# A change to a kernel

A Trainium2 kernel in raw Bass for eight cores. Each change is traced through the code before it is run; then its result is given, and at the end why.

## The inputs

The reference program's inputs, by name, type and shape, before any split over the cores:

~~~text
L0_attn_u: float32 [2, 1024, 128]
L0_attn_in_proj_w: float32 [776, 128]
L0_attn_conv1d_w: float32 [512, 1, 7]
L0_attn_conv1d_b: float32 [512]
L0_attn_dt_bias: float32 [4]
L0_attn_A_log: float32 [4]
L0_attn_D_w: float32 [4, 256]
L0_attn_D_b: float32 [4]
L0_attn_rms_w: float32 [256]
L0_attn_outproj_w: float32 [128, 256]
L0_ffn_ln1_w: float32 [4, 128]
L0_ffn_ln2_w: float32 [4, 128]
L0_ffn_wq: float32 [4, 128, 1024]
L0_ffn_wk: float32 [4, 128, 256]
L0_ffn_wv: float32 [4, 128, 256]
L0_ffn_wo: float32 [4, 1024, 128]
L0_ffn_wr: float32 [4, 128, 8]
L0_ffn_wg: float32 [4, 8, 128, 256]
L0_ffn_wu: float32 [4, 8, 128, 256]
L0_ffn_wd: float32 [4, 8, 256, 128]
~~~

## The kernel

This version passes the check below. Parts that the changes do not touch are left out, as marked.

~~~python
from contextlib import ExitStack
import numpy as np
import concourse.bass as bass
from concourse import mybir
F32 = mybir.dt.float32
F32R = mybir.dt.float32r
BF16 = mybir.dt.bfloat16
U32 = mybir.dt.uint32
ALU = mybir.AluOpType
ACT = mybir.ActivationFunctionType
AX = mybir.AxisListType
CORES = 8
P = 128
BATCH, SEQ, DM = 2, 1024, 128
SHARE = CORES // BATCH
OWN = SEQ // SHARE
OT = OWN // P
NT = SEQ // P
CW = 512
NCH = SEQ // CW
CT = CW // P
SH, SP, SN = 4, 64, 64
DI = SH * SP
TAPS = 7
PAD = TAPS // 2
CONV_ORDER = [0, 3, 1, 2]
CONV_PE = [3, 2]
RMS_EPS = 1e-5
NCHUNK = NT
NV = 2 * NCHUNK
LAYERS, NH, NKV, HD, FF, NE = 4, 16, 4, 64, 256, 8
LAST = LAYERS - 1
REP = NH // NKV
QW = REP * HD
WQKV = QW + P
WLAY = 2 + NE + NKV * HD
THETA, EPS = 10000.0, 1e-5
CLIP = 100.0
ROT = HD // 2
R_PROB, R_STAGE = 4, 3
LAG_RECIP, LAG_T, LAG_SPREAD, LAG_PV, LAG_O, LAG_DOWN = 1, 3, 3, 5, 6, 2
QUADS = [
# ... lines 43 to 46 left out
QUADS_LAST = [(0, 0), (1, 0), (0, 1), (1, 1), (2, 0), (2, 1), (3, 1), (3, 0)]
FIRST_HALVES = 2
OWN_QUERIES = {3: (0, 1), 4: (0,), 5: (1,)}
QUERY_SLOTS = 3
BLOCKS = list(dict.fromkeys((g, qt // CT) for g, qt in QUADS))
QKV_GROUPS = [(l, g) for l in range(LAST) for g, _ in BLOCKS] + [(LAST, g) for g in range(NKV)]
START = 71
GAP_LAST, GAP_HALVES, GAP_MOE = 12, 13, 16
POSITIONS = {
# ... lines 56 to 72 left out
POSITIONS_LAST = {
# ... lines 74 to 84 left out
POSITIONS_FIRST = {
# ... lines 86 to 94 left out
    def put(main=None):
        slots.append({"main": main, "side": None, "norm": None, "qk_split": None, "gu_split": None})
# ... lines 97 to 122 left out
    def stand(k, field, what):
        assert slots[k][field] is None, (k, field, slots[k][field], what)
        slots[k][field] = what
# ... lines 126 to 142 left out
SLOTS, LAGS = make_schedule()
NS = len(SLOTS)
def numbered(what):
    found = [(k, what(s)) for k, s in enumerate(SLOTS) if what(s) is not None]
    return {thing: n for n, (_, thing) in enumerate(found)}, [k for k, _ in found]
def of_kind(field, kind):
    return lambda s: s[field] if s[field] and s[field][0] == kind else None
UNIT, UNIT_SLOT = numbered(of_kind("main", "unit"))
GU, GU_SLOT = numbered(of_kind("main", "gu"))
SIDE, SIDE_SLOT = numbered(lambda s: s["side"])
ITEM, ITEM_SLOT = numbered(of_kind("side", "qk"))
WO, WO_SLOT = numbered(of_kind("side", "wo"))
ROUTER, ROUTER_SLOT = numbered(of_kind("side", "rt"))
VALUES, _ = numbered(of_kind("side", "v"))
NORM, NORM_SLOT = numbered(lambda s: s["norm"])
GU_SPLIT, GU_SPLIT_SLOT = numbered(lambda s: s["gu_split"])
QK_SPLIT, QK_SPLIT_SLOT = numbered(lambda s: s["qk_split"])
UNITS, GUS, ITEMS = list(UNIT), list(GU), list(ITEM)
CHUNKS = [(n, part) for n, u in enumerate(UNITS) for part in range(2 if u[6] > CT else 1)]
CHUNK = {c: n for n, c in enumerate(CHUNKS)}
def last_chunk(n):
    return CHUNK.get((n, 1), CHUNK[n, 0])
def place_scores():
    used, places = [-1] * 4, []
    for n, u in enumerate(UNITS):
        sets = [(b,) for b in range(4)] if u[6] <= CT else [(0, 1), (2, 3)]
        banks = min(sets, key=lambda bs: (max(used[b] for b in bs), bs))
        places.append((banks[0], max(used[b] for b in banks)))
        for b in banks:
            used[b] = n
    return places
SCORES = place_scores()
def first_unit(l):
    return sum(u[1] < l for u in UNITS)
def first_gu(l):
    return sum(m[1] < l for m in GUS)
def out_of(n):
    _, l, g, qt, *_ = UNITS[n]
    return WO["wo", l, g, qt // CT if l < LAST else 0]
def tail(events, at, lag):
    return events[at - lag] if 0 <= at - lag < NS else None
def main_at(k, kind):
    m = SLOTS[k]["main"] if 0 <= k < NS else None
    return m if m and m[0] == kind else None
def side_at(k):
    return SLOTS[k]["side"] if 0 <= k < NS else None
def norm_at(k):
    return SLOTS[k]["norm"] if 0 <= k < NS else None
def items_at(k, stage):
    return [ev for ev in ITEMS if ITEM_SLOT[ITEM[ev]] + LAGS[ev][stage] == k]
def tiles_of(l, w, c):
    return OT if l == LAST and w == 1 else CT
def expert_width(l):
    return OWN if l == LAST else CW
def own_cols(what):
    halves = OWN_QUERIES[what]
    return slice(halves[0] * P, (halves[-1] + 1) * P)
def item_width(what):
    return 2 * P * len(OWN_QUERIES[what]) if what in OWN_QUERIES else CW
def query_slot(l, g, c):
    return g % 2 if l == LAST else (l * len(BLOCKS) + BLOCKS.index((g, c))) % QUERY_SLOTS
def qkv_of(ev):
    _, l, g, _, c = ev
    return l * len(BLOCKS) + (g if l == LAST else BLOCKS.index((g, c)))
def block_of(n):
    _, l, g, qt, *_ = UNITS[n]
    return ((l, g) if l == LAST else (l, BLOCKS.index((g, qt // CT)))), query_slot(l, g, qt // CT)
def scores_before(ev):
    _, l, g, what, c = ev
    if what == 0:
        done = [n for n, u in enumerate(UNITS) if u[1] < l and u[2] == g]
    else:
        block = (l, g) if l == LAST else (l, BLOCKS.index((g, c)))
        done = [n for n in range(len(UNITS)) if block_of(n)[0] < block and block_of(n)[1] == query_slot(l, g, c)]
    return done[-1] + 1 if done else 0
def build(nc, u_tok, u_feat, w_in, conv_w, w_scan_out, rope, rope_own, mask_own, select_own, w_attn, w_o, w_layer,
          w_gate_up, w_down, out):
    with ExitStack() as ctx:
        def sb(name, shape, dt=F32):
            return ctx.enter_context(nc.sbuf_tensor(name, shape, dt))
        def sem(name):
            return ctx.enter_context(nc.semaphore(name))
# ... lines 225 to 263 left out
        R_ROW = 32
# ... lines 265 to 276 left out
        ARENA = 23040
        arena = sb("arena", [P, ARENA])
        at = [0]
        def cut(*dims, new=False):
            if new:
                at[0] = 0
            n = int(np.prod(dims))
            v = arena[:, at[0]:at[0] + n]
            at[0] += n
            assert at[0] <= ARENA, at[0]
            if len(dims) == 2:
                v = v.rearrange("p (a b) -> p a b", b=dims[1])
            if len(dims) == 3:
                v = v.rearrange("p (a b c) -> p a b c", b=dims[1], c=dims[2])
            if len(dims) == 5:
                v = v.rearrange("p (a b c d e) -> p a b c d e", b=dims[1], c=dims[2], d=dims[3], e=dims[4])
            return v
# ... lines 294 to 300 left out
        SCAN_END = at[0]
        wd = cut(NE, 2 * DM)
        w_stage = cut(R_STAGE, 2 * FF)
        sg = prob[:, 0].rearrange("p (a b) -> p a b", b=CW)
        a_t = prob[:, 1:3].rearrange("p s (f n) -> p s f n", f=2)
        y_sb = prob[:, 3].rearrange("p (s t d) -> p s t d", s=2, d=DM)
        SEQP = SEQ + 2 * PAD
        proj = cut(4, SEQP, new=True)
        xbT = cut(3, SEQ)
        c_pad = cut(SEQ + 2)
        xb = cut(NT, DI + P)
        gates = cut(NT, DI)
        unT = cut(2, SEQ)
        state = cut(DI)
        aged = cut(2, DI)
        wsm = cut(4 * P + DI + 3 * SH)
        scan_w = cut(2 * DM + 2 * SH + 4 * TAPS + 4 + 2 + 20 + SH + NV)
        tri = cut(2, P)
        ones = cut(P)
# ... lines 320 to 325 left out
        dt_s = cut(NV, SH)
        a_dt = cut(NV, SH)
        ncum = cut(NV, SH)
        cum2 = cut(2, NV * SH)
        exp_e = cut(NV, SH)
        exp_w = cut(NV, SH)
        exp_t = cut(NCHUNK, SH)
        d_t = cut(NT, SH)
        exp_a = cut(2 * SH)
        assert at[0] <= SCAN_END, (at[0], SCAN_END)
        taps_of = unT.rearrange("p a b -> p (a b)")
        diag = {j: taps_of[:, n * TAPS * P:(n + 1) * TAPS * P].rearrange("p (k n) -> p k n", n=P)
                for n, j in enumerate(CONV_PE)}
        y = xbT.rearrange("p a b -> p (a b)")[:, 0:NT * DI].rearrange("p (t d) -> p t d", d=DI)
        flat = proj.rearrange("p a b -> p (a b)")
        dec = flat[:, 0:1024].rearrange("p (r h t) -> p r h t", r=2, h=SH)
        mix = flat[:, 1024:2048].rearrange("p (r h t) -> p r h t", r=2, h=SH)
        xdt = flat[:, 2048:3072].rearrange("p (r u d) -> p r u d", r=2, u=2)
        xw = flat[:, 3072:4096].rearrange("p (r u d) -> p r u d", r=2, u=2)
# ... lines 345 to 352 left out
        cb = scan_w[:, 292:296]
# ... lines 354 to 357 left out
        ps_s = ctx.enter_context(nc.psum_tensor("ps_s", [P, 2, 2 * CW], F32))
        ps_t = ctx.enter_context(nc.psum_tensor("ps_t", [P, 2, CW], F32))
        ps_o = ctx.enter_context(nc.psum_tensor("ps_o", [P, 2, CW], F32))
        def bank(i):
            if i < 4:
                return ps_s[:, i // 2, (i % 2) * CW:(i % 2 + 1) * CW]
            return (ps_t if i < 6 else ps_o)[:, i % 2, :]
        side_bank = bank(7)
        def head_rows(j):
            return ps_o[:, 0, j % 2 * 2 * P:(j % 2 + 1) * 2 * P].rearrange("p (a n) -> p a n", a=2)
        ps_scores = ps_s[:, :, :].rearrange("p a b -> p (a b)")
        def scores_of(n, lo, hi):
            return ps_scores[:, SCORES[n][0] * CW + lo:SCORES[n][0] * CW + hi]
        s_const = sem("s_const")
        s_cstep = sem("s_cstep")
# ... lines 373 to 395 left out
        s_rlo = sem("s_rlo")
        s_heads = sem("s_heads")
        s_coef = sem("s_coef")
        s_tr = sem("s_tr")
        s_tra = sem("s_tra")
        s_trd = sem("s_trd")
        s_dd = sem("s_dd")
        s_skip = sem("s_skip")
        s_yi = sem("s_yi")
        s_xdt = sem("s_xdt")
        s_xw = sem("s_xw")
        s_aged = sem("s_aged")
        s_eg = sem("s_eg")
        s_dec = sem("s_dec")
        s_mix = sem("s_mix")
        s_y = sem("s_y")
        s_st = sem("s_st")
        s_yr = sem("s_yr")
        s_z = sem("s_z")
# ... lines 415 to 419 left out
        s_so = sem("s_so")
# ... lines 421 to 469 left out
        s_yw = sem("s_yw")
        s_ya = sem("s_ya")
        s_fin = sem("s_fin")
        s_out = sem("s_out")
        block = ctx.enter_context(nc.Block())
        def scan_unit(v):
            c, d = v // 2, v % 2
            return c, d, c if d == 0 else NT - 1 - c
        def c_cols(t, d):
            return c_pad[d * SN:(d + 1) * SN, t * P + 2 * d:t * P + 2 * d + P]
        def tiles_done(p):
            return slice(CT - 1 - p, CT + 1 + p, 2 * p + 1)
        conv_dve = [(0, 0, CW), (0, CW, CW), (1, 0, CW), (1, CW, CW), (2, 0, CW), (2, 3 * OWN, OWN)]
        conv_pe = [(3, 0, CW), (3, CW, CW), (2, CW, OWN)]
        unt_banks, so_banks = (3, 0, 1, 0), (2, 3, 2, 3)
        def heads(v):
            return v.rearrange("p (h e) -> p h e", h=SH)
        def item_of(buffer, ev):
            _, _, _, what, _ = ev
            place = buffer[:, ITEM[ev] % 2, 0:item_width(what)]
            return place.rearrange("p (a n) -> p a n", a=2) if what in OWN_QUERIES else place
        def item_table(ev, own, full):
            _, _, _, what, c = ev
            if what in OWN_QUERIES:
                return own[:, own_cols(what)].unsqueeze(1).to_broadcast([P, 2, item_width(what) // 2])
            return full[:, c * CW:(c + 1) * CW]
        def times_cosine(engine, ev):
            return engine.tensor_tensor(item_of(ra, ev), item_of(q_sb, ev), item_table(ev, cos_own, cos_t), ALU.mult)
        def times_sine(engine, ev):
            return engine.tensor_tensor(item_of(rb, ev), item_of(rb, ev), item_table(ev, sin_own, sin_t), ALU.mult)
        def high_parts(ev):
            _, l, g, what, c = ev
            b = query_slot(l, g, c)
            if what == 0:
                return [(k_hi[:, g, c * CW:(c + 1) * CW], lambda v: v)]
            top, bottom = slice(0, HD), slice(HD, P)
            if what not in OWN_QUERIES:
                return [(qs[rows, b, 2 * (what - 1) + h, :], lambda v, rows=rows: v[rows])
                        for h, rows in enumerate((top, bottom))]
            return [(qs[rows, b, 2 * pair + h, own_cols(what)], lambda v, rows=rows, pair=pair: v[rows, pair, :])
                    for h, rows in enumerate((top, bottom)) for pair in range(2)]
        def stream(l, w):
            return x_own if (l, w) == (LAST, 1) else x
        def clips_before(l, w, c):
            return NORM[l, w, c] - NCH
        N_RV = 13
        N_VAR = NT
        @block.sync
        def _(sp):
            sp.dma_start(wsm[:, 0:4 * P], w_in[:, 0:4 * P]).then_inc(s_in, 16)
            sp.dma_start(hT[:, 0:CW], u_feat[:, 0:CW]).then_inc(s_in, 16)
            sp.dma_start(hT[:, CW:SEQ], u_feat[:, CW:SEQ]).then_inc(s_in1, 16)
            sp.dma_start(scan_w[:, 264:], conv_w).then_inc(s_in2, 16)
            sp.dma_start(wsm[:, 4 * P:], w_in[:, 4 * P:]).then_inc(s_in2, 16)
            sp.dma_start(scan_w[:, 0:264], w_scan_out).then_inc(s_in2, 16)
            sp.dma_start(x[:, :, :], u_tok).then_inc(s_u, 16)
            sp.dma_start(cos_t[:, :], rope[0]).then_inc(s_u, 16)
            sp.dma_start(sin_t[:, :], rope[1]).then_inc(s_u, 16)
            sp.dma_start(select[:, :, :], select_own).then_inc(s_own, 16)
            sp.dma_start(cos_own[:, :], rope_own[0]).then_inc(s_own, 16)
            sp.dma_start(sin_own[:, :], rope_own[1]).then_inc(s_own, 16)
            for n, part in enumerate(mask_parts):
                sp.dma_start(part, mask_own[:, n * OWN:(n + 1) * OWN]).then_inc(s_own, 16)
            def load_qkv(i):
                l, g = QKV_GROUPS[i]
                sp.dma_start(wqkv[:, i % 2, :], w_attn[l * NKV + g]).then_inc(s_wqkv[i % 2], 16)
            def load_wo(n):
                _, l, g, _ = list(WO)[n]
                sp.dma_start(wo[:, n % 2, :, :], w_o[l * NKV + g]).then_inc(s_wo[n % 2], 16)
            def load_layer(l):
                sp.dma_start(wlay[:, l % 2, :], w_layer[l]).then_inc(s_wl[l % 2], 16)
            def load_expert(j):
                sp.dma_start(w_stage[:, j % R_STAGE, :], w_gate_up[j // (NCH * NE) * NE + j % NE])\
                    .then_inc(s_we[j % R_STAGE], 16)
            def load_down(l):
                sp.dma_start(wd[:, :, :], w_down[l]).then_inc(s_wd, 16)
            for i in range(2):
                load_qkv(i)
                load_wo(i)
                load_layer(i)
            load_down(0)
            for j in range(R_STAGE):
                load_expert(j)
            for k in range(NS):
                ev = side_at(k - 1)
                if ev and ev[0] == "qk":
                    i, w = ITEM[ev], item_width(ev[3])
                    sp.wait_ge(s_sf, SIDE[ev] + 1)
                    for n in range(P // ROT):
                        to, fr = slice(n * ROT, (n + 1) * ROT), slice((n ^ 1) * ROT, ((n ^ 1) + 1) * ROT)
                        sp.dma_start(rb[to, i % 2, 0:w], q_sb[fr, i % 2, 0:w]).then_inc(s_swap[i % 2], 16)
                i = SLOTS[k]["qk_split"]
                if i is not None and i + 2 < len(QKV_GROUPS):
                    sp.wait_ge(s_qlo, i + 1)
                    load_qkv(i + 2)
                ev = side_at(k)
                if ev and ev[0] == "wo" and WO[ev] + 2 < len(WO):
                    sp.wait_ge(s_side, SIDE[ev] + 1)
                    load_wo(WO[ev] + 2)
                if ev and ev[0] == "rt" and ev[2] == NCH - 1 and ev[1] + 2 < LAYERS:
                    sp.wait_ge(s_side, SIDE[ev] + 1)
                    load_layer(ev[1] + 2)
                j = SLOTS[k]["gu_split"]
                if j is not None and j + R_STAGE < len(GU_SPLIT):
                    sp.wait_ge(s_glo, j + 1)
                    load_expert(j + R_STAGE)
                m = main_at(k - LAG_DOWN, "gu")
                if m and m[1] < LAST and m[2:] == (NCH - 1, NE - 1, 1):
                    sp.wait_ge(s_dn, (GU[m] + 1) // 2)
                    load_down(m[1] + 1)
            for t in range(OT):
                sp.wait_ge(s_fin, t + 1)
                sp.dma_start(out[:, t, :], x_own[:, t, :]).then_inc(s_out, 16)
            sp.wait_ge(s_out, 16 * OT)
        @block.gpsimd
        def _(pool):
            steps = [0]
            def fill(ap, value):
                steps[0] += 1
                pool.memset(ap, value).then_inc(s_cstep, 1)
            def keep(ap, pattern, base, ch, fill_value):
                pool.affine_select(out=ap, in_=ap, compare_op=ALU.is_ge, fill=fill_value, base=base,
                                   pattern=pattern, channel_multiplier=ch).then_inc(s_const, 1)
            fill(proj[:, :, 0:PAD], 0.0)
            fill(proj[:, :, PAD + SEQ:SEQP], 0.0)
            fill(c_pad[:, 0:1], 0.0)
            fill(c_pad[:, SEQ + 1:SEQ + 2], 0.0)
            fill(ident[:, :], 0.0)
            fill(ident_b[:, :], 0.0)
            fill(causal_b[:, :], 0.0)
            fill(tri[:, :, :], 1.0)
            fill(order_b[:, :, :], 0.0)
            fill(ones[:, :], 1.0)
            fill(neg_half[:, :], -0.5)
            pool.wait_ge(s_cstep, steps[0])
            for m in (ident, ident_b):
                pool.affine_select(out=m[:, :], in_=m[:, :], compare_op=ALU.not_equal, fill=1.0, base=0,
# ... lines 607 to 613 left out
            for j in CONV_PE:
                pool.tensor_tensor(diag[j], ident[:, :].unsqueeze(1).to_broadcast([P, TAPS, P]),
                                   cw[:, j, :].unsqueeze(2).to_broadcast([P, TAPS, P]), ALU.mult).then_inc(s_diag, 1)
            keep(causal_b[:, :], [[-1, P]], 0, 1, -1e9)
            pool.iota(iota8[:, :], pattern=[[1, NE]], base=0, channel_multiplier=0,
                      allow_small_or_imprecise_dtypes=True).then_inc(s_const, 1)
            def root(n, tiles=slice(0, NT)):
                pool.wait_ge(s_var, n + 1)
                pool.tensor_tensor(rstd[:, tiles], var[:, tiles], neg_half[:, tiles], ALU.pow).then_inc(s_pow, 1)
            pool.wait_ge(s_rlo, 1)
            pool.tensor_tensor(cum_heads, cum_rows.bitcast(F32).unsqueeze(1).to_broadcast([P, SH, P]),
                               head_of_row.unsqueeze(2).to_broadcast([P, SH, P]), ALU.mult).then_inc(s_heads, 1)
            pool.wait_ge(s_coef, 3)
            for c in range(NCHUNK):
                if c < CT:
                    pool.wait_ge(s_tra, c + 1)
                    pool.wait_ge(s_trd, c + 1)
                if c >= 2:
# ... lines 632 to 639 left out
                pool.tensor_tensor(
                    xw[:, c % 2].rearrange("p u (h e) -> p (u h) e", h=SH),
                    xdt[:, c % 2].rearrange("p u (h e) -> p (u h) e", h=SH),
                    exp_w[:, 2 * c:2 * c + 2, :].rearrange("p u h -> p (u h)").unsqueeze(2)
                    .to_broadcast([P, 2 * SH, SP]), ALU.mult).then_inc(s_xw, 1)
                if c >= NCHUNK - 2:
                    root(c - (NCHUNK - 2), tiles_done(c - (NCHUNK - 2)))
# ... lines 647 to 653 left out
            def add_expert(m):
                _, l, c, e, _ = GUS[m]
                yi, dst, tiles = m // 2, stream(l, 1), slice(c * CT, c * CT + tiles_of(l, 1, c))
                pool.wait_ge(s_yw, yi + 1)
                if e:
                    pool.wait_ge(s_ya, yi)
                else:
                    pool.wait_ge(s_clip, clips_before(l, 1, c) + 1)
                pool.tensor_tensor(dst[:, tiles, :], dst[:, tiles, :], y_sb[:, yi % 2, 0:tiles_of(l, 1, c), :], ALU.add)\
                    .then_inc(s_ya, 1)
# ... lines 664 to 669 left out
                    root(N_VAR + NORM[l, w, c], slice(c * CT, c * CT + tiles_of(l, w, c)))
            root(N_VAR + len(NORM), slice(0, OT))
        @block.scalar
        def _(act):
            for j in CONV_ORDER:
                for c in range(NCH):
                    i = CONV_ORDER.index(j) * NCH + c
                    act.wait_ge(s_pj, i + 1)
                    if i == 0:
                        act.wait_ge(s_cstep, 4)
                    act.activation(proj[:, j, PAD + c * CW:PAD + (c + 1) * CW], bank(i % 4), ACT.Copy)\
                        .then_inc(s_pje, 1)
            act.wait_ge(s_mag, 1)
            act.activation(exp_a[:, :], hc[:, 8:16], ACT.Exp)
            act.activation(dt_e[:, :, :], dt_u[:, :, :], ACT.Exp, scale=-1.0).then_inc(s_dte, 1)
            act.wait_ge(s_one, 1)
            act.activation(dt_l[:, :, :], dt_u[:, :, :], ACT.Ln).then_inc(s_dtl, 1)
            def silu(part):
                j, col, n = part
                cols = slice(col, col + n)
                if part in conv_pe:
                    i = conv_pe.index(part)
                    act.wait_ge(s_cpe, i + 1)
                    dst = c_pad[:, 1 + col:1 + col + n] if j == 3 else xbT[:, j, cols]
                    ins = act.activation(dst, bank(4 + i)[:, 0:n], ACT.Silu, bias=cb[:, j:j + 1])
                else:
                    act.wait_ge(s_conv, conv_dve.index(part) + 1)
                    ins = act.activation(xbT[:, j, cols], xbT[:, j, cols], ACT.Silu)
                ins.then_inc(s_silu, 1)
            for part in conv_dve[0:2] + conv_pe[0:1] + conv_dve[2:3]:
                silu(part)
            act.wait_ge(s_cum, 1)
            for d in range(2):
                rows = slice(d * SN, (d + 1) * SN)
# ... lines 704 to 721 left out
            for n in range(CT):
                act.wait_ge(s_tr, 2 * n + 1)
                act.activation(xb[:, n, :], bank(2 * n)[:, 0:DI + P], ACT.Copy).then_inc(s_tra, 1)
            def skip(t):
                for h in range(SH):
                    ins = act.activation(y[:, t, h * SP:(h + 1) * SP], xb[:, t, h * SP:(h + 1) * SP], ACT.Copy,
                                         scale=d_t[:, t, h:h + 1])
                ins.then_inc(s_yi, 1)
            def tile_squares(p):
                act.wait_ge(s_yr, NT + 2 * p + 2)
                for t in range(NT)[tiles_done(p)]:
                    ins = act.activation(squares[:, t, :], y[:, t, :], ACT.Square, accum_out=ssq[:, t:t + 1])
                ins.then_inc(s_ssq, 1)
            for v in range(NV):
                act.wait_ge(s_eg, v + 1)
                if v >= 2:
                    act.wait_ge(s_mix, v - 1)
                for h in range(SH):
                    ins = act.activation(dec[:, v % 2, h, :], bank(v % 2)[:, h * P:(h + 1) * P], ACT.Exp,
                                         bias=ncum[:, v, h:h + 1])
                ins.then_inc(s_dec, 1)
                if v == 1:
                    act.wait_ge(s_skip, 1)
                    act.wait_ge(s_trd, CT)
                if 1 <= v <= NT:
                    skip(scan_unit(v - 1)[2])
                if v > NT + 2 and v % 2 == 1:
                    tile_squares((v - NT - 3) // 2)
            tile_squares(NT // 2 - 1)
            for p in range(NT // 2):
                act.wait_ge(s_unt, p + 1)
                src = bank(unt_banks[p]).rearrange("p (t j n) -> p j t n", t=2, j=2)
                dst = unT.rearrange("p j (t n) -> p j t n", n=P)
                for j in range(2):
# ... lines 756 to 790 left out
            def high(ev):
                act.wait_ge(s_rs, ITEM[ev] + 1)
                if scores_before(ev):
                    act.wait_ge(s_s, scores_before(ev))
                for out_piece, piece in high_parts(ev):
                    ins = act.activation(out_piece, piece(item_of(ra, ev)), ACT.Copy)
                ins.then_inc(s_hi, 1)
            def transposed_out(n):
                quad, p, hh, nk = n // 4 % 2, UNITS[n][4], UNITS[n][5], UNITS[n][6]
                for part in range(2 if nk > CT else 1):
                    ch = CHUNK[n, part]
                    k0, k1 = part * CT, min(nk, part * CT + CT)
                    act.wait_ge(s_t, ch + 1)
                    if n // 4 >= 2:
                        act.wait_ge(s_pv, n // 4 - 1)
                    act.activation(prob_t[:, quad, p, hh, k0:k1, :],
                                   ps_t[:, ch % 2, 0:(k1 - k0) * P].rearrange("p (k n) -> p k n", n=P),
                                   ACT.Copy).then_inc(s_ev, 1)
            def spread_out(j):
                act.wait_ge(s_rt, j + 1)
                if j >= 2:
                    act.wait_ge(s_oe, j - 1)
                act.activation(r_out[:, j % 2, :, :], head_rows(j), ACT.Copy).then_inc(s_rw, 1)
# ... lines 814 to 827 left out
            def gate(m):
                _, l, c, e, fh = GUS[m]
                n = expert_width(l)
                act.wait_ge(s_gu, m + 1)
                if m >= 2:
                    act.wait_ge(s_a, m - 1)
                if m < first_gu(l) + 2:
                    act.wait_ge(s_t, last_chunk(first_unit(l + 1) - R_PROB) + 1)
                act.activation(sg[:, m % 2, 0:n], bank(m % 2 * 2)[:, 0:n], ACT.Silu).then_inc(s_sg, 1)
            def weigh_expert(m):
                _, l, c, e, _ = GUS[m]
# ... lines 839 to 849 left out
            def router_exp(ev):
                _, l, c = ev
                tiles = slice(c * CT, c * CT + tiles_of(l, 1, c))
                act.wait_ge(s_rv, ROUTER[ev] * N_RV + 1)
                act.activation(pe_[:, tiles, :], pe_[:, tiles, :], ACT.Exp).then_inc(s_re, 1)
            def qk_high(i):
                act.wait_ge(s_wqkv[i % 2], 16 * (i // 2 + 1))
                done = [ev for ev in ITEMS if qkv_of(ev) == i - 2]
                if done:
                    act.wait_ge(s_side, SIDE[done[-1]] + 1)
                act.activation(wqk_hi[:, i % 2, 0:QW], wqkv[:, i % 2, 0:QW], ACT.Copy)
                act.activation(wqk_hi[:, i % 2, QW:], wqkv[:, i % 2, QW:], ACT.Copy, scale=HD ** -0.5).then_inc(s_qhi, 1)
            def expert_high(j):
                act.wait_ge(s_we[j % R_STAGE], 16 * (j // R_STAGE + 1))
                if j >= 2:
                    act.wait_ge(s_gu, 2 * (j - 1))
                act.activation(wg_hi[:, j % 2, :], w_stage[:, j % R_STAGE, :], ACT.Copy).then_inc(s_ghi, 1)
# ... lines 867 to 893 left out
                    weigh_expert(GU[m])
        @block.vector
        def _(dve):
            vs = [0]
            def step(ins):
                vs[0] += 1
                ins.then_inc(s_vs, 1)
                dve.wait_ge(s_vs, vs[0])
            dve.wait_ge(s_in2, 48)
            dve.wait_ge(s_cstep, 4)
            taps = [0]
            def convolve(*parts):
                for j, _, _ in parts:
                    dve.wait_ge(s_pje, CONV_ORDER.index(j) * NCH + NCH)
                for k in range(TAPS):
                    for j, col, n in parts:
                        dst, src = xbT[:, j, col:col + n], proj[:, j, col + k:col + k + n]
                        if k == 0:
                            ins = dve.tensor_scalar(dst, src, cw[:, j, 0:1], cb[:, j:j + 1], ALU.mult, ALU.add)
                        else:
                            dve.wait_ge(s_tap, taps[0] + 1)
                            taps[0] += 1
                            ins = dve.scalar_tensor_tensor(out=dst, in0=src, scalar=cw[:, j, k:k + 1], in1=dst,
                                                           op0=ALU.mult, op1=ALU.add)
                        ins.then_inc(s_tap if k < TAPS - 1 else s_conv, 1)
# ... lines 919 to 923 left out
            dve.scalar_tensor_tensor(out=dt_u[:, :, :], in0=dtr[:, :, :], scalar=-1.0, in1=dtr[:, :, :],
                                     op0=ALU.mult, op1=ALU.max).then_inc(s_mag, 1)
            dve.wait_ge(s_dte, 1)
            dve.tensor_scalar(dt_u[:, :, :], dt_e[:, :, :], 1.0, None, ALU.add).then_inc(s_one, 1)
# ... lines 928 to 938 left out
            dve.scalar_tensor_tensor(out=a_dt[:, :, :], in0=dt_s[:, :, :], scalar=-1.0,
                                     in1=exp_a[:, 0:SH].unsqueeze(1).to_broadcast([P, NV, SH]),
                                     op0=ALU.mult, op1=ALU.mult).then_inc(s_adt, 1)
            convolve(*conv_dve[3:4])
            dve.wait_ge(s_cum, 1)
# ... lines 944 to 948 left out
            dve.scalar_tensor_tensor(out=cum2[:, :, :], in0=flat_sums[0], scalar=-1.0, in1=flat_sums[1],
                                     op0=ALU.mult, op1=ALU.subtract).then_inc(s_cum2, 1)
            dve.tensor_tensor(exp_w[:, :, :], bank(7)[:, 2 * P:2 * P + NV * SH].rearrange("p (v h) -> p v h", h=SH),
                              ncum[:, :, :], ALU.add).then_inc(s_wexp, 1)
# ... lines 953 to 957 left out
            dve.tensor_tensor(d_t[:, :, :], bank(5)[:, 3 * P:3 * P + NT * SH].rearrange("p (t h) -> p t h", h=SH),
                              hc[:, 16:20].unsqueeze(1).to_broadcast([P, NT, SH]), ALU.add).then_inc(s_skip, 1)
            for n in range(CT):
                dve.wait_ge(s_tr, 2 * n + 2)
                dve.tensor_copy(xb[:, NT - 1 - n, :], bank(2 * n + 1)[:, 0:DI + P]).then_inc(s_trd, 1)
            def own_products(v):
                return bank(4 + v % 2).rearrange("p (a q e) -> p a q e", a=2, q=4)[:, :, 0:4:3, :]
            def by_pairs(ap):
                return ap.rearrange("p (a b e) -> p a b e", a=2, b=2)
            def combine(v):
                c, d, t = scan_unit(v)
                dve.wait_ge(s_y, v + 1)
                if v < NT:
                    dve.wait_ge(s_yi, v + 1)
                else:
                    dve.wait_ge(s_yr, NT)
                ins = dve.tensor_tensor(by_pairs(y[:, t, :]), by_pairs(y[:, t, :]), own_products(v), ALU.add)
                if c:
                    vs[0] += 2
                    ins.then_inc(s_vs, 1)
                    dve.wait_ge(s_yr, v - 1)
                    dve.tensor_tensor(heads(tmp[:, v % 2, :]), heads(bank(6 + d)[:, DI:2 * DI]),
                                      exp_e[:, v, :].unsqueeze(2).to_broadcast([P, SH, SP]), ALU.mult).then_inc(s_vs, 1)
                if d and c < NCHUNK - 1:
                    if c:
                        dve.wait_ge(s_aged, c)
                        dve.tensor_tensor(state, aged[:, c % 2, :], bank(7)[:, 0:DI], ALU.add).then_inc(s_st, 1)
                    else:
                        dve.tensor_copy(state, bank(7)[:, 0:DI]).then_inc(s_st, 1)
                if c:
                    dve.wait_ge(s_vs, vs[0])
                    ins = dve.tensor_tensor(y[:, t, :], y[:, t, :], tmp[:, v % 2, :], ALU.add)
                ins.then_inc(s_yr, 1)
            def tile_variances(p):
                dve.wait_ge(s_ssq, p + 1)
                dve.tensor_scalar(var[:, tiles_done(p)], ssq[:, tiles_done(p)], 1.0 / DI, RMS_EPS, ALU.mult, ALU.add)\
                    .then_inc(s_var, 1)
            def gated(p):
                dve.wait_ge(s_pow, p + 1)
                dve.wait_ge(s_zs, NT // 2)
                for t in range(NT)[tiles_done(p)]:
                    ins = dve.scalar_tensor_tensor(out=y[:, t, :], in0=y[:, t, :], scalar=rstd[:, t:t + 1],
                                                   in1=gates[:, t, :], op0=ALU.mult, op1=ALU.mult)
                ins.then_inc(s_un, 1)
            for v in range(NV + 1):
                if v < NV:
                    c, d, t = scan_unit(v)
                    dve.wait_ge(s_dec, v + 1)
                    if v >= 2:
                        dve.wait_ge(s_y, v - 1)
                    dve.tensor_tensor(mix[:, v % 2], dec[:, v % 2],
                                      bank(2 + v % 2)[:, 0:P].unsqueeze(1).to_broadcast([P, SH, P]), ALU.mult)\
                        .then_inc(s_mix, 1)
                if v >= 1:
                    combine(v - 1)
                if v > NT + 1 and v % 2 == 1:
                    tile_variances((v - NT - 3) // 2)
                if v > NT + 2 and v % 2 == 0:
                    gated((v - NT) // 2 - 2)
            tile_variances(NT // 2 - 1)
            gated(NT // 2 - 1)
            def moments(src, tiles):
                for t in range(NT)[tiles]:
                    step(dve.bn_stats(bn[:, t % 2, :], src[:, t, :]))
                    step(dve.bn_aggr(mean_var[:, t, :], bn[:, t % 2, :]))
                dve.tensor_scalar(var[:, tiles], mean_var[:, tiles, 1], EPS, None, ALU.add).then_inc(s_var, 1)
            def normalise(src, t):
                return dve.tensor_scalar(src[:, t, :], src[:, t, :], mean_var[:, t, 0:1], rstd[:, t:t + 1],
                                         ALU.subtract, ALU.mult)
            dve.wait_ge(s_u, 48)
            for p in range(NT // 2):
                dve.wait_ge(s_so, p + 1)
                tiles = tiles_done(p)
                dve.tensor_tensor(x[:, tiles, :], bank(so_banks[p])[:, 0:2 * DM].rearrange("p (t d) -> p t d", t=2),
# ... lines 1032 to 1041 left out
            def clip(src, tiles):
                clips[0] += 1
                dve.tensor_scalar(src[:, tiles, :], src[:, tiles, :], -CLIP, CLIP, ALU.max, ALU.min)\
                    .then_inc(s_clip, 1)
                dve.wait_ge(s_clip, clips[0])
            def norm_squares(l, w, c):
# ... lines 1048 to 1063 left out
                dve.wait_ge(s_sq, q + 1)
                dve.tensor_scalar(var[:, tiles], ssq[:, tiles], 1.0 / DM, EPS, ALU.mult, ALU.add).then_inc(s_var, 1)
            def norm_scale(l, w, c):
                src, n, q = stream(l, w), tiles_of(l, w, c), NORM[l, w, c]
                tiles = slice(c * CT, c * CT + n)
                dve.wait_ge(s_pow, N_VAR + q + 1)
                dve.tensor_tensor(hn[:, 0:n, :], src[:, tiles, :],
                                  rstd[:, tiles].unsqueeze(2).to_broadcast([P, n, DM]), ALU.mult).then_inc(s_hn, 1)
            def side_add(ev):
                _, l, g, c = ev
                dst, n = stream(l, 1), tiles_of(l, 1, c)
                dve.wait_ge(s_side, SIDE[ev] + 1)
                tiles = slice(c * CT, c * CT + n)
                dve.tensor_tensor(dst[:, tiles, :], side_bank[:, 0:n * P].rearrange("p (t d) -> p t d", t=n),
                                  dst[:, tiles, :], ALU.add).then_inc(s_sf, 1)
            def norm_low(ev):
                kind, i = ev[0], SIDE[ev]
                dve.wait_ge(s_sf, i + 1)
                if kind == "tr":
                    _, l, w, c = ev
                    cols = slice(c * CW, c * CW + tiles_of(l, w, c) * P)
                    dve.tensor_tensor(h_lo[:, cols], hT[:, cols], h_hi[:, cols].bitcast(F32), ALU.subtract)\
                        .then_inc(s_hl, 1)
                else:
                    cols = slice(ev[1] * P, (ev[1] + 1) * P)
                    dve.tensor_tensor(own_lo[:, cols], own_T[:, cols], own_hi[:, cols].bitcast(F32), ALU.subtract)\
                        .then_inc(s_ol, 1)
            def multiply(ev):
                i = ITEM[ev]
                dve.wait_ge(s_sf, SIDE[ev] + 1)
                if i >= 2:
                    dve.wait_ge(s_lo, i - 1)
                times_cosine(dve, ev).then_inc(s_rc, 1)
            def rotate(ev):
                i = ITEM[ev]
                dve.wait_ge(s_swap[i % 2], 64 * (i // 2 + 1))
                times_sine(dve, ev).then_inc(s_rp, 1)
                dve.wait_ge(s_rc, i + 1)
                dve.wait_ge(s_rp, i + 1)
                dve.tensor_tensor(item_of(ra, ev), item_of(ra, ev), item_of(rb, ev), ALU.add).then_inc(s_rs, 1)
# ... lines 1104 to 1118 left out
            def maximum(n):
                dve.wait_ge(s_s, n + 1)
                dve.tensor_reduce(negmax[:, n % R_ROW:n % R_ROW + 1], scores_of(n, 0, UNITS[n][6] * P), AX.X, ALU.max,
                                  negate=True).then_inc(s_m, 1)
            def row_recips(j):
                dve.wait_ge(s_e, 4 * j + 4)
                col = 4 * j % R_ROW
                if j >= 1:
                    dve.wait_ge(s_rt, j)
                dve.reciprocal(rrow[:, 0:4], rowsum[:, col:col + 4]).then_inc(s_r, 1)
                dve.wait_ge(s_r, j + 1)
                dve.tensor_copy(r_wide[:, :].rearrange("p (h d) -> p h d", d=HD),
                                rrow[:, 0:4].unsqueeze(2).to_broadcast([P, 4, HD])).then_inc(s_w, 1)
            def quad_out(n):
                j = n // 4
                ring, col = out_of(n) % 2, UNITS[n][3] % CT * P
                dve.wait_ge(s_rw, j + 1)
                dve.wait_ge(s_pv, j + 1)
                if out_of(n) >= 2:
                    dve.wait_ge(s_side, SIDE[list(WO)[out_of(n) - 2]] + 1)
                dve.tensor_tensor(o_t[:, ring, :, col:col + P],
                                  head_rows(j), r_out[:, j % 2, :, :], ALU.mult).then_inc(s_oe, 1)
            def half(m):
                _, l, c, e, fh = GUS[m]
                n, yi = expert_width(l), m // 2
                dve.wait_ge(s_sg, m + 1)
                if yi >= 2:
                    dve.wait_ge(s_dn, yi - 1)
                if m < first_gu(l) + 4:
                    dve.wait_ge(s_t, last_chunk(first_unit(l + 1) - R_PROB + 1 + yi % 2) + 1)
                dve.tensor_tensor(a_t[:, yi % 2, fh, 0:n], sg[:, m % 2, 0:n], bank(m % 2 * 2 + 1)[:, 0:n], ALU.mult)\
                    .then_inc(s_a, 1)
            def router_first(ev):
                _, l, c = ev
                n = tiles_of(l, 1, c)
                tiles, i = slice(c * CT, c * CT + n), ROUTER[ev]
                logits = side_bank[:, 0:n * NE].rearrange("p (t e) -> p t e", e=NE)
                dve.wait_ge(s_side, SIDE[ev] + 1)
                dve.tensor_reduce(r1[:, tiles], logits, AX.X, ALU.max).then_inc(s_rmax, 1)
                dve.wait_ge(s_rmax, i + 1)
                dve.tensor_tensor(pe_[:, tiles, :], logits, r1[:, tiles].unsqueeze(2).to_broadcast([P, n, NE]),
                                  ALU.subtract).then_inc(s_rv, 1)
                dve.wait_ge(s_rv, i * N_RV + 1)
                dve.sem_inc(s_sf, 1)
# ... lines 1163 to 1167 left out
                def rstep(ins, alone=False):
                    rv[0] += 1
                    ins.then_inc(s_rv, 1)
                    dve.wait_ge(s_rv, i * N_RV + rv[0])
                    if alone:
                        dve.sem_inc(s_alone, 1)
                def wide(ap, m):
                    return ap.unsqueeze(2).to_broadcast([P, n, m])
# ... lines 1176 to 1199 left out
            def qk_low(i):
                dve.wait_ge(s_qhi, i + 1)
                dve.tensor_tensor(wqk_lo[:, i % 2, 0:QW], wqkv[:, i % 2, 0:QW], wqk_hi[:, i % 2, 0:QW].bitcast(F32),
                                  ALU.subtract)
                dve.scalar_tensor_tensor(out=wqk_lo[:, i % 2, QW:], in0=wqkv[:, i % 2, QW:], scalar=HD ** -0.5,
                                         in1=wqk_hi[:, i % 2, QW:].bitcast(F32), op0=ALU.mult, op1=ALU.subtract)\
                    .then_inc(s_qlo, 1)
            def expert_low(j):
                dve.wait_ge(s_ghi, j + 1)
                dve.tensor_tensor(wg_lo[:, j % 2, :], w_stage[:, j % R_STAGE, :], wg_hi[:, j % 2, :].bitcast(F32),
                                  ALU.subtract).then_inc(s_glo, 1)
# ... lines 1211 to 1254 left out
        def _(pe):
# ... lines 1256 to 1277 left out
            def convolve(i):
                j, col, n = conv_pe[i]
                for k in range(TAPS):
                    ins = pe.matmul(bank(4 + i)[:, 0:n], diag[j][:, k, :], proj[:, j, col + k:col + k + n],
                                    start=(k == 0), stop=(k == TAPS - 1))
                ins.then_inc(s_cpe, 1)
# ... lines 1284 to 1312 left out
            for n in range(NT):
                t = n // 2 if n % 2 == 0 else NT - 1 - n // 2
                if n == 5:
                    pe.wait_ge(s_skip, 1)
                for j in range(3):
                    ins = pe.transpose(bank(n)[:, j * P:(j + 1) * P], xbT[:, j, t * P:(t + 1) * P], ident[:, :])
                ins.then_inc(s_tr, 1)
            pe.wait_ge(s_tra, CT)
            pe.wait_ge(s_trd, CT)
            pe.wait_ge(s_heads, 1)
            def decays(v):
                c, d, t = scan_unit(v)
                rows = slice(d * SN, (d + 1) * SN)
                if v >= 2:
                    pe.wait_ge(s_dec, v - 1)
                    pe.wait_ge(s_mix, v - 1)
                pe.matmul(bank(v % 2), unit_rows[:, v:v + 1].to_broadcast([P, P]),
                          cum_heads.rearrange("p h t -> p (h t)"), start=True, stop=False)
                pe.matmul(bank(v % 2), ident_b[:, :], order_b[:, d, :].unsqueeze(1).to_broadcast([P, SH, P]),
                          start=False, stop=True)
                pe.matmul(bank(2 + v % 2)[:, 0:P], xbT[rows, 2, t * P:(t + 1) * P], c_cols(t, d),
                          start=True, stop=True).then_inc(s_eg, 1)
            def products(v):
                c, d, t = scan_unit(v)
                pe.wait_ge(s_mix, v + 1)
                pe.wait_ge(s_xdt, v + 1)
                if v >= 2:
                    pe.wait_ge(s_yr, v - 1)
                for h in range(SH):
                    two = slice(h // 2 * 2 * SP, (h // 2 + 1) * 2 * SP)
                    ins = pe.matmul(bank(4 + d)[:, h * P:(h + 1) * P], mix[:, v % 2, h, :], xdt[:, c % 2, d, two],
                                    start=True, stop=True)
                if d and c < NCHUNK - 1:
                    pe.wait_ge(s_xw, c + 1)
                    for e in range(2):
                        b_cols = slice(DI + e * SN, DI + (e + 1) * SN)
                        ins = pe.matmul(bank(7)[e * SN:(e + 1) * SN, 0:DI], xb[:, scan_unit(2 * c + e)[2], b_cols],
                                        xw[:, c % 2, e, :], start=True, stop=True)
                if c > 0:
                    pe.wait_ge(s_st, c)
                    ins = pe.matmul(bank(6 + d)[:, DI:2 * DI], c_cols(t, d), state[d * SN:(d + 1) * SN, :],
                                    start=True, stop=True)
                ins.then_inc(s_y, 1)
            for v in range(NV + 1):
                if v < NV:
                    decays(v)
                if v >= 1:
                    products(v - 1)
            def transpose_gated(p):
                pe.wait_ge(s_un, p + 1)
                if p >= 2:
                    pe.wait_ge(s_une, p - 1)
                for k, t in enumerate(range(NT)[tiles_done(p)]):
                    for j in range(2):
                        ins = pe.transpose(bank(unt_banks[p])[:, (k * 2 + j) * P:(k * 2 + j + 1) * P],
                                           y[:, t, j * P:(j + 1) * P], ident[:, :])
                ins.then_inc(s_unt, 1)
            for p in range(NT // 2 + 1):
                if p < NT // 2:
                    transpose_gated(p)
                if p >= 1:
# ... lines 1374 to 1376 left out
                    for k, t in enumerate(range(NT)[tiles_done(p - 1)]):
                        for j in range(2):
                            ins = pe.matmul(bank(so_banks[p - 1])[:, k * P:(k + 1) * P], unT[:, j, t * P:(t + 1) * P],
                                            wout[:, j, :], start=(j == 0), stop=(j == 1))
                    ins.then_inc(s_so, 1)
            def split_product(dst, w_hi, w_lo, hi, lo):
                pe.matmul(dst, w_hi, hi, start=True, stop=False)
                pe.matmul(dst, w_hi, lo, start=False, stop=False)
                return pe.matmul(dst, w_lo, hi, start=False, stop=True)
            def fill_side(ev):
# ... lines 1387 to 1410 left out
                if kind == "qk":
# ... lines 1412 to 1414 left out
                    if what in OWN_QUERIES:
                        cols, n = own_cols(what), item_width(what) // 2
                        pe.wait_ge(s_ol, cols.stop // P)
                        for p in range(2):
                            ins = split_product(side_bank[:, p * n:(p + 1) * n], wqk_hi[:, b, p * P:(p + 1) * P],
# ... lines 1420 to 1487 left out
            def spread(j):
                pe.wait_ge(s_w, j + 1)
                if j >= 1:
                    pe.wait_ge(s_oe, j)
                for p in range(2):
                    ins = pe.transpose(head_rows(j)[:, p, :], r_wide[:, p * P:(p + 1) * P],
                                       ident[:, :])
                ins.then_inc(s_rt, 1)
# ... lines 1496 to 1556 left out
def layouts(a, core):
# ... lines 1558 to 1567 left out
    cb = a["L0_attn_conv1d_b"][perm].reshape(4, P).T
    rms = a["L0_attn_rms_w"].reshape(2, P).T
    def rows(v):
        return np.broadcast_to(v[None], (P, v.size))
    small = np.concatenate([cw, cb, rms, rows(a["L0_attn_dt_bias"]), rows(a["L0_attn_dt_bias"]),
                            rows(a["L0_attn_A_log"]), rows(a["L0_attn_A_log"]), rows(a["L0_attn_D_b"]),
                            np.tile(np.eye(SH, dtype=np.float32), (P // SH, 1)),
                            np.tile(np.repeat(np.eye(NV, dtype=np.float32), SH, axis=0), (2, 1))], axis=1)
# ... lines 1576 to 1601 left out
def kernel(**inputs):
    import concourse.bacc as bacc
    from concourse.bass_utils import run_bass_kernel_spmd
    a = {k: np.asarray(v) for k, v in inputs.items()}
    maps = [{n: np.ascontiguousarray(v) for n, v in layouts(a, core).items()} for core in range(CORES)]
    nc = bacc.Bacc("TRN2", target_bir_lowering=False, num_devices=CORES)
    aps = {n: nc.dram_tensor(n, v.shape, F32, kind="ExternalInput").ap() for n, v in maps[0].items()}
    out = nc.dram_tensor("out", (P, OT, DM), F32, kind="ExternalOutput").ap()
    build(nc, out=out, **aps)
    r = run_bass_kernel_spmd(nc, maps, core_ids=list(range(CORES)))
    each = np.stack([r.results[core]["out"] for core in range(CORES)]).reshape(BATCH, SHARE, P, OT, DM)
    return each.transpose(0, 3, 2, 1, 4).reshape(BATCH, SEQ, DM)
~~~

## The check

Each version is built for the chip and then run in the instruction-level simulator with its race detector on. The run must end, and the outputs must be finite and agree with the reference within bounds. A version can fail by a data race, a semaphore race, a deadlock, NaN or inf, wrong values, a read of memory that it has not written, or a refusal by the build. The simulator fills memory that was never written with NaN and refuses most reads of bytes that still belong to an earlier tile.

## Change 1, to the kernel above

~~~diff
--- before.py
+++ after.py
@@ -307,7 +307,7 @@
         SEQP = SEQ + 2 * PAD
         proj = cut(4, SEQP, new=True)
         xbT = cut(3, SEQ)
-        c_pad = cut(SEQ + 2)
+        c_pad = cut(2, SEQ + 2)
         xb = cut(NT, DI + P)
         gates = cut(NT, DI)
         unT = cut(2, SEQ)
@@ -332,7 +332,7 @@
         exp_t = cut(NCHUNK, SH)
         d_t = cut(NT, SH)
         exp_a = cut(2 * SH)
-        assert at[0] <= SCAN_END, (at[0], SCAN_END)
+        assert at[0] <= ARENA, at[0]
         taps_of = unT.rearrange("p a b -> p (a b)")
         diag = {j: taps_of[:, n * TAPS * P:(n + 1) * TAPS * P].rearrange("p (k n) -> p k n", n=P)
                 for n, j in enumerate(CONV_PE)}
@@ -402,6 +402,7 @@
         s_dd = sem("s_dd")
         s_skip = sem("s_skip")
         s_yi = sem("s_yi")
+        s_yd = sem("s_yd")
         s_xdt = sem("s_xdt")
         s_xw = sem("s_xw")
         s_aged = sem("s_aged")
@@ -476,7 +477,7 @@
             c, d = v // 2, v % 2
             return c, d, c if d == 0 else NT - 1 - c
         def c_cols(t, d):
-            return c_pad[d * SN:(d + 1) * SN, t * P + 2 * d:t * P + 2 * d + P]
+            return c_pad[:, d, t * P + 2 * d:t * P + 2 * d + P]
         def tiles_done(p):
             return slice(CT - 1 - p, CT + 1 + p, 2 * p + 1)
         conv_dve = [(0, 0, CW), (0, CW, CW), (1, 0, CW), (1, CW, CW), (2, 0, CW), (2, 3 * OWN, OWN)]
@@ -547,6 +548,7 @@
                 load_qkv(i)
                 load_wo(i)
                 load_layer(i)
+            sp.wait_ge(s_so, NT // 2)
             load_down(0)
             for j in range(R_STAGE):
                 load_expert(j)
@@ -592,8 +594,7 @@
                                    pattern=pattern, channel_multiplier=ch).then_inc(s_const, 1)
             fill(proj[:, :, 0:PAD], 0.0)
             fill(proj[:, :, PAD + SEQ:SEQP], 0.0)
-            fill(c_pad[:, 0:1], 0.0)
-            fill(c_pad[:, SEQ + 1:SEQ + 2], 0.0)
+            fill(c_pad[:, :, :], 0.0)
             fill(ident[:, :], 0.0)
             fill(ident_b[:, :], 0.0)
             fill(causal_b[:, :], 0.0)
@@ -676,7 +677,7 @@
                     i = CONV_ORDER.index(j) * NCH + c
                     act.wait_ge(s_pj, i + 1)
                     if i == 0:
-                        act.wait_ge(s_cstep, 4)
+                        act.wait_ge(s_cstep, 3)
                     act.activation(proj[:, j, PAD + c * CW:PAD + (c + 1) * CW], bank(i % 4), ACT.Copy)\
                         .then_inc(s_pje, 1)
             act.wait_ge(s_mag, 1)
@@ -690,8 +691,13 @@
                 if part in conv_pe:
                     i = conv_pe.index(part)
                     act.wait_ge(s_cpe, i + 1)
-                    dst = c_pad[:, 1 + col:1 + col + n] if j == 3 else xbT[:, j, cols]
-                    ins = act.activation(dst, bank(4 + i)[:, 0:n], ACT.Silu, bias=cb[:, j:j + 1])
+                    if j == 3:
+                        for d in range(2):
+                            rows = slice(d * SN, (d + 1) * SN)
+                            ins = act.activation(c_pad[rows, d, 1 + col:1 + col + n], bank(4 + i)[rows, 0:n], ACT.Silu,
+                                                 bias=cb[rows, j:j + 1])
+                    else:
+                        ins = act.activation(xbT[:, j, cols], bank(4 + i)[:, 0:n], ACT.Silu, bias=cb[:, j:j + 1])
                 else:
                     act.wait_ge(s_conv, conv_dve.index(part) + 1)
                     ins = act.activation(xbT[:, j, cols], xbT[:, j, cols], ACT.Silu)
@@ -743,7 +749,7 @@
                 if v == 1:
                     act.wait_ge(s_skip, 1)
                     act.wait_ge(s_trd, CT)
-                if 1 <= v <= NT:
+                if v <= NT and v % 2 == 1:
                     skip(scan_unit(v - 1)[2])
                 if v > NT + 2 and v % 2 == 1:
                     tile_squares((v - NT - 3) // 2)
@@ -900,7 +906,7 @@
                 ins.then_inc(s_vs, 1)
                 dve.wait_ge(s_vs, vs[0])
             dve.wait_ge(s_in2, 48)
-            dve.wait_ge(s_cstep, 4)
+            dve.wait_ge(s_cstep, 3)
             taps = [0]
             def convolve(*parts):
                 for j, _, _ in parts:
@@ -967,8 +973,10 @@
             def combine(v):
                 c, d, t = scan_unit(v)
                 dve.wait_ge(s_y, v + 1)
-                if v < NT:
-                    dve.wait_ge(s_yi, v + 1)
+                if v < NT and d == 0:
+                    dve.wait_ge(s_yi, c + 1)
+                elif v < NT:
+                    dve.wait_ge(s_yd, c + 1)
                 else:
                     dve.wait_ge(s_yr, NT)
                 ins = dve.tensor_tensor(by_pairs(y[:, t, :]), by_pairs(y[:, t, :]), own_products(v), ALU.add)
@@ -1008,6 +1016,13 @@
                     dve.tensor_tensor(mix[:, v % 2], dec[:, v % 2],
                                       bank(2 + v % 2)[:, 0:P].unsqueeze(1).to_broadcast([P, SH, P]), ALU.mult)\
                         .then_inc(s_mix, 1)
+                if v == 1:
+                    dve.wait_ge(s_skip, 1)
+                    dve.wait_ge(s_tra, CT)
+                if v < NT and v % 2 == 1:
+                    dve.tensor_tensor(heads(y[:, scan_unit(v)[2], :]), heads(xb[:, scan_unit(v)[2], 0:DI]),
+                                      d_t[:, scan_unit(v)[2], :].unsqueeze(2).to_broadcast([P, SH, SP]), ALU.mult)\
+                        .then_inc(s_yd, 1)
                 if v >= 1:
                     combine(v - 1)
                 if v > NT + 1 and v % 2 == 1:
@@ -1322,7 +1337,6 @@
             pe.wait_ge(s_heads, 1)
             def decays(v):
                 c, d, t = scan_unit(v)
-                rows = slice(d * SN, (d + 1) * SN)
                 if v >= 2:
                     pe.wait_ge(s_dec, v - 1)
                     pe.wait_ge(s_mix, v - 1)
@@ -1330,7 +1344,7 @@
                           cum_heads.rearrange("p h t -> p (h t)"), start=True, stop=False)
                 pe.matmul(bank(v % 2), ident_b[:, :], order_b[:, d, :].unsqueeze(1).to_broadcast([P, SH, P]),
                           start=False, stop=True)
-                pe.matmul(bank(2 + v % 2)[:, 0:P], xbT[rows, 2, t * P:(t + 1) * P], c_cols(t, d),
+                pe.matmul(bank(2 + v % 2)[:, 0:P], xbT[:, 2, t * P:(t + 1) * P], c_cols(t, d),
                           start=True, stop=True).then_inc(s_eg, 1)
             def products(v):
                 c, d, t = scan_unit(v)
@@ -1350,7 +1364,7 @@
                                         xw[:, c % 2, e, :], start=True, stop=True)
                 if c > 0:
                     pe.wait_ge(s_st, c)
-                    ins = pe.matmul(bank(6 + d)[:, DI:2 * DI], c_cols(t, d), state[d * SN:(d + 1) * SN, :],
+                    ins = pe.matmul(bank(6 + d)[:, DI:2 * DI], c_cols(t, d), state,
                                     start=True, stop=True)
                 ins.then_inc(s_y, 1)
             for v in range(NV + 1):
~~~

### Trace

1. The hunks, in order.
- `c_pad = cut(2, SEQ + 2)`: 1026 more floats per partition, so later scan buffers shift.
- The assert now compares with `ARENA` instead of `SCAN_END`.
- New semaphore `s_yd`.
- `c_cols` takes all 128 partitions of block `d`.
- SP waits `s_so` at 4 before `load_down(0)` and the expert loads.
- Pool: one fill of all of `c_pad` replaces two. ACT and DVE wait `s_cstep` at 3 instead of 4.
- ACT: `silu` for `j == 3` becomes two half-partition activations.
- ACT: `skip` runs only for odd v up to 7.
- DVE: odd units below NT get their skip product on DVE, incrementing `s_yd`. `combine` waits accordingly.
- PE: K goes from 64 to 128 in the B·C product and the state product.

2. Space. Does the scan layout still fit 23040 floats? New visible cuts: proj 4120, xbT 3072, c_pad 2052, xb 3072, gates 2048, unT 2048, state 256, aged 512, wsm 780, scan_w 338, tri 256, ones 128, which is 18682. The tail from `dt_s` to `exp_a` adds 520, making 19202. Lines 320 to 325 are left out, but can be bounded: `wd` is 2048 and `w_stage` 1536, so `SCAN_END` is at most 23040 - 3584 = 19456. The old layout passed its assert with 18176 visible, so the hidden cuts are at most 1280. The new total is at most 20482. The new assert holds.

3. The scan may now run past `SCAN_END`, by at most 1026 floats, which lies inside `wd` (2048). Who writes `wd` first? `load_down(0)`, now behind `sp.wait_ge(s_so, NT // 2)`. PE increments `s_so` for p = 1 to 4, once each, so 4 means the last output matmul is complete. The tail holds such things as `exp_a`, `d_t`, `exp_w` and perhaps `ncum`, `ones` and part of `scan_w`. Are all their readers finished by then?
- DVE reads `exp_e` in `combine`, ahead of `gated(3)` and its `s_un`, which PE awaits.
- ACT's `dec` reads `ncum`, and DVE awaits `s_dec`.
- Pool's last `xw` (c = 7) has no PE wait, because `if d and c < NCHUNK - 1` excludes it. However, Pool runs `root` after it, and `gated` waits `s_pow`. The Trainium skill's GPSIMD page says each core takes the next instruction only after finishing its share of the earlier one, so a completed `root` covers that read.
- `wout` is read by the very matmuls that increment `s_so`.

The ordering closes through `s_un` and `s_so`.

4. Can that SP wait deadlock? What does the scan still need from SP? Inputs, `w_scan_out`, `u_tok`, rope and masks are all issued above the wait, as are the first qkv, wo and layer loads. On ACT, `expert_high`, which needs `s_we`, is defined after the `unT` evacuation, so it is called later. On DVE, `expert_low` likewise follows `gated(NT // 2 - 1)`. On PE, the `s_so` matmuls come before the layer functions. Nothing visible that leads to `s_so` = 4 waits on `s_wd` or `s_we`. No cycle.

5. The shift moves xb, gates, unT and the rest against the layer buffers in the lower arena (lines 294 to 300 are left out). Which layer writes could come before the scan's end? The visible early DMA writers into the arena were `wd` and `w_stage`, both now behind the wait. A norm of chunk 0 needs tiles 0 to 3, and tile 0 is in `tiles_done(3)` = {0, 7}, added after `s_so` 4. Chunk 1 needs tile 7, also p = 3. Layer data derived from a normalised chunk therefore follows the last scan matmul. Buffers whose cut is not printed cannot be judged further.

6. `s_cstep`. Fills in order: two proj pads, then `c_pad`, so 3 covers all three, as 4 covered four before. Pool itself waits `steps[0]`, which counts itself. ACT waits 3 at i = 0, before its later `c_pad` writes, so memset and silu writes are ordered.

7. `c_pad` contents. Block 0 gets rows 0 to 63 and block 1 rows 64 to 127, columns 1 to 1024. The complements and columns 0 and 1025 stay zero. `c_cols(0, 0)` covers columns 0 to 127 and `c_cols(7, 1)` columns 898 to 1025, in bounds of 1026. The halves start at partitions 0 and 64, as do `bank(4 + i)[rows]` and `cb[rows]`. Only the second activation leads to `then_inc(s_silu, 1)`, so the count per part is unchanged; the page on PSUM calls ScalarE's queue strict FIFO, so it covers the first. PE's zeros come from Pool: PE waits `s_tra` at 4, ACT's program before it waited `s_cstep` 3, so they are ordered.

8. K = 128 products. `xbT[:, 2, ...]` times `c_cols(t, d)`: the other direction's rows multiply zeros, and `xbT` plane 2 is written on all partitions, since its parts in `conv_dve` and `conv_pe` cover all columns and each is written as `xbT[:, j, cols]`. For the state, `c > 0` with `s_st` at c: `tensor_copy(state, bank(7)[:, 0:DI])` in `combine(1)` writes all 128 partitions, from both halves e = 0, 1. So the state is finite and written at c = 1. Could DVE overwrite it while PE reads the larger range? `combine(2c+1)` waits `s_y` at 2c+2, past both readers. Closed. Shapes: lhsT [128, 128], rhs [128, 256], out [128, 256].

9. Skip split. ACT v = 1, 3, 5, 7 handles units 0, 2, 4, 6: tiles 0 to 3, `s_yi` 1 to 4. `combine(0)` waits `s_yi` 1, `combine(6)` waits 4. DVE v = 1, 3, 5, 7 handles tiles 7, 6, 5, 4, `s_yd` 1 to 4. `combine(1)` runs at DVE v = 2 and waits `s_yd` 1; `combine(7)` at v = 8 waits 4. Each increment is issued an iteration earlier on the same queue, so no deadlock. `combine(8)` adds to tile 4 after `s_yr` 8. All eight tiles are initialised once.

10. The new DVE product. `y` aliases `xbT` planes 0 and 1; could PE still be transposing them? DVE waited `s_tr` at 8 in its copies (2n+2, n = 3), so all transposes are finished. It reads `xb` tiles 7 to 4, which DVE wrote itself. The page on VectorE warns that the DRAIN does not make a same-engine read-after-write safe, so is a wait in between? At v = 0 DVE waits `s_dec` 1, which needs `s_eg` 1 from PE, and PE waited `s_trd` at 4. Ordered. `d_t` is covered by `dve.wait_ge(s_skip, 1)`. `y` read in `combine` is covered by `s_yd`. Operands are SBUF, all start at partition 0, [P, 4, 64] each with a broadcast `d_t`. `vs` is untouched, since the product increments `s_yd` only.

11. Does ACT at v = 3 wait on anything that waits on the new DVE step? ACT needs `s_mix` 2, which DVE issues before its product at v = 1. DVE there waits `s_tra` at 4, done before ACT's scan loop. No cycle.

12. Weighing. No fault was found. The riskiest access is the first `wd` load over the overrunning scan tail, closed by `sp.wait_ge(s_so, NT // 2)`. Next is the DVE write of `y` over `xbT`, closed by the `s_tr` wait at 8. What remains is the unprinted layer cuts and any unseen wait on `s_yi` or `s_cstep`. The forecast is a pass.

Verdict before the run: it passes the check (chance of passing: 86 in 100).

### Result

The version passed the check. It also gave the right result on a Trainium2 chip.

## Why change 1 passed

A near version failed with a data race:

~~~text
RaceCondition: Serialization hazard (Pool instruction with Q7 core 4 writing SBUF partitions 64-79 then Pool instruction with Q7 core 0 writing SBUF partitions 64-79): the earlier instruction is Pool instruction #6 and engine Pool is only synchronized with Pool instructions through #4 when the current instruction issues; two Q7 cores both reading, or both writing, the same 16 SBUF partitions at the same time can corrupt data and hang the Pool engine (seen on trn2 hardware). Make the Pool engine wait for the earlier instruction's completion before it issues the current one.
Earlier instruction:
[cut]
~~~

From that version to this one:

~~~diff
--- before.py
+++ after.py
@@ -595,9 +595,5 @@
             fill(proj[:, :, 0:PAD], 0.0)
             fill(proj[:, :, PAD + SEQ:SEQP], 0.0)
-            for d in range(2):
-                rows, others = slice(d * SN, (d + 1) * SN), slice((1 - d) * SN, (2 - d) * SN)
-                fill(c_pad[rows, d, 0:1], 0.0)
-                fill(c_pad[rows, d, SEQ + 1:SEQ + 2], 0.0)
-                fill(c_pad[others, d, :], 0.0)
+            fill(c_pad[:, :, :], 0.0)
             fill(ident[:, :], 0.0)
             fill(ident_b[:, :], 0.0)
@@ -682,5 +678,5 @@
                     act.wait_ge(s_pj, i + 1)
                     if i == 0:
-                        act.wait_ge(s_cstep, 4)
+                        act.wait_ge(s_cstep, 3)
                     act.activation(proj[:, j, PAD + c * CW:PAD + (c + 1) * CW], bank(i % 4), ACT.Copy)\
                         .then_inc(s_pje, 1)
@@ -911,5 +907,5 @@
                 dve.wait_ge(s_vs, vs[0])
             dve.wait_ge(s_in2, 48)
-            dve.wait_ge(s_cstep, 4)
+            dve.wait_ge(s_cstep, 3)
             taps = [0]
             def convolve(*parts):
@@ -1021,4 +1017,7 @@
                                       bank(2 + v % 2)[:, 0:P].unsqueeze(1).to_broadcast([P, SH, P]), ALU.mult)\
                         .then_inc(s_mix, 1)
+                if v == 1:
+                    dve.wait_ge(s_skip, 1)
+                    dve.wait_ge(s_tra, CT)
                 if v < NT and v % 2 == 1:
                     dve.tensor_tensor(heads(y[:, scan_unit(v)[2], :]), heads(xb[:, scan_unit(v)[2], 0:DI]),
~~~

The easiest place to break is the zeroing of `c_pad` on Pool. `fill` issues memsets back to back, and `pool.wait_ge(s_cstep, steps[0])` comes only after the last of them. So no two fills in that run, next to each other or not, may put different Q7 cores on the same 16 partitions. `fill(c_pad[:, :, :], 0.0)` starts at partition 0 and spans all 128, like the `proj` fills before it and the `ident` fill after it: core 4 always writes 64-79.

The near version had `fill(c_pad[others, d, :], 0.0)`. For d = 0 this starts at partition 64, so core 0 writes 64-79. The message names just that pair: core 4, then core 0, with Pool synchronized only through #4. The earlier write is likely one of the two `proj` fills; the later one is likely that first `others` fill. The rule comes from the message, with the core map counted from the operand's start partition. The GPSIMD page supports the missing order: consecutive Pool instructions are no barrier between cores.

The other new risk, `wd` over the longer scan layout, is held by `sp.wait_ge(s_so, NT // 2)`.

The trace in hindsight. The forecast was right. The sums 18682, 520, 19202 and 20482, the `c_cols` ranges and the semaphore counts all recount.

Step 12 decided it by naming `wd`, closed by the `s_so` wait, as the riskiest access. That risk is real and is closed. Step 6 counted the fills for ACT and DVE but did not ask which Q7 cores write which partitions in successive memsets, the risk that the near version shows.

Steps 2, 3 and 5 rest partly on left-out lines (cuts, layer buffers); step 12 left unseen waits on `s_yi` or `s_cstep` open. The pass settles those doubts for the simulated run.

To carry over. When a change adds or reshapes Pool memsets issued with no wait between them, compare the start partitions of all their operands, not only of neighbours (in the near version two fills on partitions 0 to 63 stand between the `proj` fills and the first `others` fill): a start at 64 and a full-width operand in one such run put two Q7 cores on the same 16 partitions.
